# A change to a kernel

A Trainium2 kernel in raw Bass. Each change is traced through the code before it is run; then its result is given, and at the end why.

## The inputs

From the reference program:

~~~python
kernel_name = 'mk_seq_preln_d1_jaxref_r4_4fa99f'
~~~

The reference program's inputs, by name, type and shape:

~~~text
L0_attn_x: float32 [4, 512, 512]
L0_attn_W_in: float32 [512, 2368]
L0_attn_b_in: float32 [2368]
L0_attn_conv_w: float32 [4, 1, 1280]
L0_attn_conv_b: float32 [1280]
L0_attn_A_log: float32 [64]
L0_attn_dt_bias: float32 [64]
L0_attn_D_param: float32 [64]
L0_attn_norm_w: float32 [1024]
L0_attn_W_out: float32 [1024, 512]
L0_attn_b_out: float32 [512]
L0_ffn_gate_w: float32 [32, 512]
L0_ffn_gate_bias: float32 [32]
L0_ffn_w1: float32 [32, 512, 256]
L0_ffn_w2: float32 [32, 256, 512]
L0_ffn_w3: float32 [32, 512, 256]
L0_ffn_shared_gate: float32 [512, 512]
L0_ffn_shared_up: float32 [512, 512]
L0_ffn_shared_down: float32 [512, 512]
~~~

## The kernel

This version passes the check below. Parts that the changes do not touch are left out, as marked.

~~~python
from contextlib import ExitStack
from typing import Any, NamedTuple
import concourse.bass as bass
from concourse import mybir
ALU = mybir.AluOpType
ACT = mybir.ActivationFunctionType
AX = mybir.AxisListType
F32 = mybir.dt.float32
BF16 = mybir.dt.bfloat16
I32 = mybir.dt.int32
U32 = mybir.dt.uint32
P = 128
HID = 512
KH = HID // P
# ... lines 15 to 20 left out
HALO = TAPS - 1
# ... lines 22 to 24 left out
CHUNKS = TOKENS // P
# ... lines 26 to 38 left out
Z, X, XT = (1, 2), (7, 1, 6), (2, 0)
# ... lines 40 to 43 left out
EXPERTS = 32
# ... lines 45 to 53 left out
BATCH = 4
# ... lines 55 to 58 left out
NBUF = 8
# ... lines 60 to 66 left out
X2_AT = SG_AT + KH * FS
GWT_AT = X2_AT + BATCH * HID
GB_AT = GWT_AT + KH * EXPERTS
TURNED = 2
# ... lines 71 to 83 left out
class Early(NamedTuple):
    ident: Any
# ... lines 86 to 89 left out
    xn: Any
    win: Any
    xnT: Any
# ... lines 93 to 99 left out
    def sg(self):
        return self.part(SG_AT, KH * FS).rearrange("p (k f) -> p k f", k=KH)
    def x2i(self):
        return self.part(X2_AT, BATCH * HID).rearrange("p (c h) -> p c h", h=HID)
    def gwT(self):
        return self.part(GWT_AT, KH * EXPERTS).rearrange("p (k e) -> p k e", e=EXPERTS)
    def gbias(self):
        return self.part(GB_AT, EXPERTS)
    def gw(self):
        return self.xn[0:EXPERTS, :].rearrange("e (q k) -> e k q", k=KH)
# ... lines 110 to 116 left out
    def wait_ge(self, sem, value):
        self(sem, value)
class Chain:
    def __init__(self, eng, sem):
        self.eng, self.sem, self.k = eng, sem, 0
# ... lines 122 to 139 left out
def mamba_stage(nc, early, x, W_in, b_in, conv_w, conv_b, A_log, dt_bias, D_param, norm_w, W_out, b_out,
                cum_dram, ecum_dram, x2_dram, rows_dram, made_dram, gate_w, gate_bias, shared_gate):
    signals = []
    with ExitStack() as ctx:
        def sb(name, shape, dt=F32):
            return ctx.enter_context(nc.sbuf_tensor(name, shape, dt))
        def sem(name):
            signals.append(nc.alloc_semaphore(name=name))
            return signals[-1]
        def sems(name, n):
            return [sem(f"{name}{i}") for i in range(n)]
        bank = early.bank
        ident, tri, half_exp, eps, zeros = early.ident, early.tri, early.half_exp, early.eps, early.zeros
        xn, win = early.xn, early.win
# ... lines 154 to 174 left out
        xnT = sb("xnT", [P, 2, KH, HALO + P])
# ... lines 176 to 200 left out
        S = sb("S", [P, INNER])
# ... lines 202 to 217 left out
        xnT_ps = sem("xnT_ps"); dt_ps = sem("dt_ps"); bc_ps = sem("bc_ps"); z_ps = sems("z_ps", 2)
# ... lines 219 to 238 left out
        def _(sp):
# ... lines 240 to 249 left out
            def cum_out(n):
                if here(n):
                    wait(cumT_rd, n + 1)
                    for q in range(PIECES):
                        wait(cum_ld[q], 16 * (n - 1))
                    sp.dma_start(cum_dram[n % 2], cumT[:, :]).then_inc(cum_st, 16)
            def cum_back(n, q):
                if here(n):
                    wait(cum_st, 16 * (n + 1))
                    wait(diag_ps[q], n)
                    rows_of = cum_dram[n % 2].rearrange("(q h) l -> q (h l)", q=PIECES)
                    sp.dma_start(L[:, q].rearrange("p h l -> p (h l)"),
                                 rows_of[q:q + 1, :].to_broadcast([P, PH * P])).then_inc(cum_ld[q], 16)
            def ecum_out(n):
                if here(n) and carried(n):
                    wait(ecumT_rd, carries(n))
                    wait(ecx_ld, 16 * TH * (carries(n) - 1))
                    sp.dma_start(ecum_dram[n % 2], ecumT[:, :]).then_inc(ec_st, 16)
            def ecum_back(n):
                if here(n) and carried(n):
                    wait(ec_st, 16 * carries(n))
                    for h in range(2):
                        wait(off_ev[h], carries(n) - 1)
                    per_tile = ecum_dram[n % 2].rearrange("(t j) l -> j t l", j=TH)
                    for j in range(TH):
                        sp.dma_start(ecx[j * HD:(j + 1) * HD, :, :],
                                     per_tile[j:j + 1, :, :].to_broadcast([HD, KI, P])).then_inc(ecx_ld, 16)
            def load_next(n):
                if here(n) and here(n + 2):
                    wait(xn_rd, n + 1)
                    wait(xb_rd, n + 1)
                    load_x(n + 2)
            def store(n):
# ... lines 283 to 298 stand in the diff
                    sp.dma_start(rows_dram[2 * P * s:2 * P * (s + 1), :].rearrange("(p a) h -> p a h", a=2),
                                 zeros[:, :].unsqueeze(1).to_broadcast([P, 2, PITCH2])).then_inc(zero_st, 16)
            def clear_made(s):
# ... lines 302 to 307 stand in the diff
                wait(bc_ps, CHUNKS)
                wait(dt_ps, CHUNKS)
                for j in range(2):
                    wait(z_ps[j], CHUNKS)
                for g in range(XG):
                    wait(x_ps[g], CHUNKS)
                for c in range(BATCH):
                    wait(x2_st[c % 2], 16 * (c // 2 + 1))
                    sp.dma_start(early.x2i()[:, c, :], x2_rows[c, :, :]).then_inc(early_ld, 16)
                sp.dma_start(early.gbias(), gate_bias.rearrange("(a n) -> a n", a=1).to_broadcast([P, EXPERTS]))\
                    .then_inc(early_ld, 16)
# ... lines 319 to 326 stand in the diff
                sp.wait_ge(x2_st[p], 16 * (CHUNKS // 2))
            sp.wait_ge(zero_st, 16 * 2 * CHUNKS)
            sp.wait_ge(early_ld, 16 * 7)
        @block.gpsimd
        def _(pool):
            wait = Waits(pool)
            nc.gpsimd.memset(ident[:, :], 0.0).then_inc(pool_set, 1)
            nc.gpsimd.memset(tri[:, :], 1.0).then_inc(pool_set, 1)
            nc.gpsimd.memset(later[:, :], 1.0).then_inc(pool_set, 1)
            nc.gpsimd.memset(ones[:, :], 1.0).then_inc(consts, 1)
            nc.gpsimd.memset(half_exp[:, :], -0.5).then_inc(pool_set, 1)
            nc.gpsimd.memset(eps[:, 0:1], LN_EPS).then_inc(pool_set, 1)
            nc.gpsimd.memset(eps[:, 1:2], RMS_EPS).then_inc(pool_set, 1)
            pool.wait_ge(pool_set, 6)
            nc.gpsimd.affine_select(out=ident[:, :], in_=ident[:, :], compare_op=ALU.not_equal, fill=1.0,
# ... lines 342 to 381 left out
            def early_root():
                wait(e_var, 1)
                nc.gpsimd.tensor_tensor(early.rstd[:, 0:BATCH], early.mv[:, 0:BATCH, 1], eps[:, 0:1].to_broadcast([P, BATCH]),
                                        ALU.add).then_inc(e_add, 1)
                wait(e_add, 1)
                nc.gpsimd.tensor_tensor(early.rstd[:, 0:BATCH], early.rstd[:, 0:BATCH],
                                        half_exp[:, :].to_broadcast([P, BATCH]), ALU.pow).then_inc(e_root, 1)
            def step(s):
                residual(s)
                norm_root(s + 2)
                decay_state(s - 1)
                masked(s, 3)
                if s == CHUNKS:
                    early_root()
                rms_root(s - 1)
            for s in range(-3, CHUNKS + 4):
                step(s)
        @block.scalar
        def _(act):
# ... lines 401 to 420 left out
            def take_xnT(n):
                if here(n):
                    wait(xnT_ps, n + 1)
                    wait(dt_ps, n - 1)
                    wait(bc_ps, n - 1)
                    for j in range(2):
                        wait(z_ps[j], n - 1)
                    for g in range(XG):
                        wait(x_ps[g], n - 1)
                    halo = xnT[:, n % 2, :, 0:HALO]
                    if carried(n):
                        wait(xnT_rd, n)
                        nc.scalar.activation(halo, xnT[:, (n - 1) % 2, :, P:P + HALO], ACT.Copy)
                    else:
                        nc.scalar.activation(halo, ident[:, 0:KH * HALO].rearrange("p (k l) -> p k l", l=HALO),
                                             ACT.Copy, scale=0.0)
                    nc.scalar.activation(xnT[:, n % 2, :, HALO:HALO + P],
                                         bank[XNT][:, :].rearrange("p (k l) -> p k l", l=P), ACT.Copy)\
                        .then_inc(xnT_rd, 1)
# ... lines 440 to 472 left out
            def take_cum(n):
                if here(n):
# ... lines 475 to 477 left out
                    nc.scalar.activation(cum_s[:, n % 2, :], bank[CUM][:, 0:HEADS], ACT.Copy).then_inc(cums_rd, 1)
            def take_cumT(n):
                if here(n):
                    wait(cum_ps, n + 1)
                    wait(cum_st, 16 * n)
                    nc.scalar.activation(cumT[:, :], bank[CUM][0:HEADS, 3 * HEADS:3 * HEADS + P], ACT.Copy)\
# ... lines 484 to 508 left out
            def step(s):
                differences(s - 3, 1, 1)
                tanh_bc(s - 2)
                decays(s - 3, 1)
                differences(s - 3, 0, 1)
                tanh_x(s - 2, 1)
                decays(s - 3, 0)
                tanh_z(s - 2, 1)
                differences(s - 2, 2, 0)
                exp_dt(s - 1)
                differences(s - 2, 2, 1)
                differences(s - 2, 3, 0)
                decays(s - 2, 2)
                differences(s - 2, 3, 1)
                tanh_x(s - 1, 2)
                exp_cum(s - 1)
                tanh_z(s - 2, 0)
                decays(s - 2, 3)
                differences(s - 2, 0, 0)
                take_cumT(s - 1)
                square(s - 3, 1)
                take_cum(s - 1)
                take_xnT(s)
                tanh_x(s - 1, 0)
                differences(s - 2, 1, 0)
                exp_cumT(s - 1)
                square(s - 3, 0)
            for s in range(-3, CHUNKS + 4):
                step(s)
            for c in range(TURNED):
                wait(e_turn, c + 1)
                nc.scalar.activation(early.xnT[:, c], bank[1 + c][:, :].rearrange("p (k t) -> p k t", t=P),
                                     ACT.Copy).then_inc(e_xnT, 1)
        @block.vector
        def _(dve):
# ... lines 544 to 552 left out
            def normed(n):
                if here(n):
                    wait(rstd_rd, n + 1)
                    wait(var_rd, n + 1)
                    wait(xnT_ps, n)
                    nc.vector.tensor_scalar(xn[:, :], x_in[:, n % 2, :], mv[:, 0:1], rstd[:, 0:1],
# ... lines 559 to 648 left out
            def convolve_x(n, g):
                if here(n):
# ... lines 651 to 656 left out
                    convolve(n, cvx[:, n % 2, t0:t1, :], bank[X[g]][:, 0:(t1 - t0) * (P + HALO)], t0, t1 - t0)\
# ... lines 658 to 772 left out
            def head_gains():
                for t in range(KI):
                    ins = nc.vector.tensor_scalar(dD[:, t, :], ident[:, :], cols[:, D0 + t:D0 + t + 1], None, ALU.mult)
# ... lines 776 to 781 left out
            def early_stats():
                wait(early_ld, 16 * 7)
                for c in range(BATCH):
                    own.then(nc.vector.bn_stats(stat[:, :], early.x2i()[:, c, :]))
                    ins = nc.vector.bn_aggr(early.mv[:, c, :], stat[:, :])
# ... lines 787 to 789 left out
                nc.vector.memset(early.rows()[:, :, HID:PITCH2], 0.0).then_inc(e_pad, 1)
            def early_gate():
                wait(e_gw, 1)
                nc.vector.tensor_copy(early.gwT(), bank[4][:, 0:KH * EXPERTS].rearrange("p (k e) -> p k e", e=EXPERTS))\
                    .then_inc(e_gwT, 1)
            def early_normed():
                wait(e_root, 1)
                for c in range(BATCH):
                    nc.vector.tensor_scalar(early.rows()[:, c, 0:HID], early.x2i()[:, c, :], early.mv[:, c, 0:1],
                                            early.rstd[:, c:c + 1], ALU.subtract, ALU.mult).then_inc(e_xn, 1)
            def step(s):
                out_rows(s - 3)
                carried_y(s - 2, 1)
                take_z(s - 1, 0)
                add_diag(s - 2, 1)
                take_bs(s - 1)
                steplen(s)
                gate_y(s - 2, 1)
                if s == CHUNKS + 1:
                    early_stats()
                convolve_x(s, 2)
                if s + 1 > 0:
                    stats(s + 1)
                silu_x(s - 1, 1)
                convolve_x(s, 0)
                silu_x(s - 1, 2)
                add_diag(s - 2, 0)
                take_z(s, 1)
                if s + 1 > 0:
                    normed(s + 1)
                mask_cb(s - 1)
                gate_y(s - 2, 0)
                add_state(s - 2, 0)
                scale_x(s - 1, 1)
                convolve_x(s, 1)
                convolve_bc(s)
                masked(s - 1, 2)
                silu_z(s - 1, 1)
                add_state(s - 2, 1)
                decay_weights(s)
                sum_squares(s - 2)
                silu_bc(s)
                silu_x(s, 0)
                decay_x(s - 1, 0)
                dt_in(s + 1)
                decay_x(s - 1, 1)
                silu_z(s - 1, 0)
                masked(s - 1, 1)
                carried_y(s - 1, 0)
                if s == CHUNKS + 1:
                    early_gate()
                mean_square(s - 2)
                if s == CHUNKS + 1:
                    early_normed()
                scale_x(s - 1, 0)
                masked(s - 1, 0)
# ... lines 846 to 849 left out
            for s in range(-3, CHUNKS + 4):
                step(s)
        @block.tensor
        def _(pe):
# ... lines 854 to 856 left out
            nc.tensor.transpose(bank[0][:, 0:ROWS], rows[:, :], ident[0:ROWS, 0:ROWS])
            pe.wait_ge(drow_rd, 1)
            nc.tensor.transpose(bank[0][:, D0:D0 + KI], drow[:, :], ident[0:KI, 0:KI]).then_inc(cols_ps, 1)
            pe.wait_ge(vset, 1)
            xd_flat = xd[:, :, :, :].rearrange("p a h c -> p a (h c)")
            def turn_xn(n):
                if here(n):
# ... lines 864 to 866 left out
                    for k in range(KH):
                        ins = nc.tensor.transpose(bank[XNT][:, k * P:(k + 1) * P], xn[:, k * P:(k + 1) * P], ident[:, :])
                    ins.then_inc(xnT_ps, 1)
            def project_dt(n):
                if here(n):
# ... lines 872 to 875 left out
                    for k in range(KH):
                        ins = nc.tensor.matmul(bank[DT][:, 0:HEADS], xnT[:, n % 2, k, HALO:HALO + P],
                                               win[:, k, DT0:PROJ], start=(k == 0), stop=(k == KH - 1))
                    ins.then_inc(dt_ps, 1)
            def project(n, into, c0, tiles, halo):
                wide = P + halo
                for t in range(tiles):
                    for k in range(KH):
                        ins = nc.tensor.matmul(into[:, t * wide:(t + 1) * wide],
                                               win[:, k, c0 + t * P:c0 + (t + 1) * P],
                                               xnT[:, n % 2, k, HALO - halo:HALO + P],
                                               start=(k == 0), stop=(k == KH - 1))
# ... lines 888 to 909 left out
            def project_x(n, g):
                if here(n):
# ... lines 912 to 920 left out
                    project(n, bank[X[g]], X0 + GROUP[g] * P, GROUP[g + 1] - GROUP[g], HALO).then_inc(x_ps[g], 1)
# ... lines 922 to 931 left out
            def bc_products(n):
                if here(n):
# ... lines 934 to 936 left out
                    if kept(n):
                        ins = nc.tensor.transpose(bank[CB][:, P:2 * P], bt[:, :], ident[:, :])
# ... lines 939 to 1009 left out
            def turn_x(n, h):
                if here(n):
# ... lines 1012 to 1019 left out
                    for k in range(4 * h, 4 * h + 4):
                        ins = nc.tensor.transpose(bank[XT[h]][:, (k % 4) * P:(k % 4 + 1) * P], cvx[:, n % 2, k, :],
                                                  ident[:, :])
# ... lines 1023 to 1030 left out
            def step(s):
                turn_x(s - 1, 1)
                turn_xn(s + 1)
                project_bc(s)
                state(s - 2, 1)
                project_out(s - 2, 0)
                project_dt(s + 1)
                project_z(s, 0)
                diagonal(s - 1, 2)
                turn_x(s - 1, 0)
                diagonal(s - 1, 3)
                bc_products(s)
                sum_columns(s - 2)
                carry(s - 1, 0)
                project_out(s - 2, 1)
                state(s - 1, 0)
                carry(s - 1, 1)
                project_x(s + 1, 2)
                project_x(s + 1, 0)
                diagonal(s - 1, 0)
                cumulate(s + 1)
                diagonal(s - 1, 1)
                project_z(s + 1, 1)
                project_x(s + 1, 1)
            def early_turns():
                for c in range(TURNED):
                    wait(e_xn, c + 1)
                    for k in range(KH):
                        ins = nc.tensor.transpose(bank[1 + c][:, k * P:(k + 1) * P],
                                                  early.rows()[:, c, 0:HID].rearrange("p (q k) -> p k q", k=KH)[:, k, :],
                                                  ident[:, :])
                    ins.then_inc(e_turn, 1)
                wait(e_gwT, 1)
                wait(vpe2_rd, CHUNKS)
# ... lines 1065 to 1072 stand in the diff
                    ins = nc.tensor.transpose(bank[4][:, k * EXPERTS:(k + 1) * EXPERTS], early.gw()[:, k, :],
                                              ident[0:EXPERTS, 0:EXPERTS])
                ins.then_inc(e_gw, 1)
            for s in range(-3, CHUNKS + 4):
                if s == CHUNKS + 1:
                    early_gate()
                step(s)
            early_turns()
    nc.clear_and_free_semaphores(signals)
    nc.all_engine_barrier()
def moe_stage(nc, early, x2_dram, rows_dram, made_dram, w1, w2, w3, shared_up, shared_down, out):
    with ExitStack() as ctx:
        def sb(name, shape, dt=F32):
            return ctx.enter_context(nc.sbuf_tensor(name, shape, dt))
        def sem(name):
            return ctx.enter_context(nc.semaphore(name))
        def sems(name, n):
            return [sem(f"{name}{i}") for i in range(n)]
        bank = early.bank
        ident, tri_f, half_exp, eps, zeros = early.ident, early.tri, early.half_exp, early.eps, early.zeros
        gbias, sg, gwT, xn, mv, rstd = early.gbias(), early.sg(), early.gwT(), early.rows(), early.mv, early.rstd
# ... lines 1094 to 1099 stand in the diff
        first_f = sb("first_f", [P, BATCH, EXPERTS])
        goes_on = sb("goes_on", [P, BATCH, EXPERTS])
        kth = sb("kth", [P, TOPK, BATCH * EXPERTS])
        su = sb("su", [P, KH, FS])
        sd = sb("sd", [P, KS, HID])
        bx = sb("bx", [P, 4, HID])
        xnT_m = sb("m_xnT", [P, XT_SLOTS - TURNED, KH, P])
        stat = sb("m_stat", [P, BATCH, 6])
        vpe = sb("m_vpe", [P, BATCH])
        tg = sb("tg", [P, 2, KS * P])
        hT = sb("hT", [P, 2, KS, P])
        tl = sb("tl", [P, BATCH, EXPERTS])
        score = sb("score", [P, BATCH, EXPERTS])
        sc = sb("sc", [P, BATCH, EXPERTS])
# ... lines 1114 to 1132 left out
        part = early.xn[:, :].rearrange("p (k e) -> p k e", k=TOPK)
        place = sb("place", [P, TOPK, BATCH])
        token_i = sb("token_i", [P, CHUNKS], I32)
        rowno_i = sb("rowno_i", [P, EXPERTS], I32)
        rowno = sb("rowno", [P, EXPERTS])
        choice = sb("choice", [P, TOPK])
        match = sb("match", [P, 2, TOPK])
        found = sb("found", [P, 2])
        dest = sb("dest", [P, 4], U32)
        row_of = sb("row_of", [P, CHUNKS, TOPK], U32)
        wk = sb("wk", [P, CHUNKS, TOPK])
        w1s = sb("w1s", [P, NBUF, KH, F])
        w3s = sb("w3s", [P, NBUF, KH, F])
        w2s = sb("w2s", [P, NBUF, KF, HID])
        te = tg[:, 1, 0:F]
        ae = tg[:, 1, F:2 * F]
        def hTe(e):
            return hT[:, 1, KF * (e % 2):KF * (e % 2) + KF, :]
        def xnT(c):
            slot = c % XT_SLOTS
            return early.xnT[:, slot] if slot < TURNED else xnT_m[:, slot - TURNED]
        def x2c(c):
            m = c - BATCH
            tile = (w1s, w3s, w2s)[m % 6 // 2]
            return tile[:, 6 + m // 6].rearrange("p a f -> p (a f)")[:, m % 2 * HID:(m % 2 + 1) * HID]
        def rows_of(c, n):
            if c < XN:
                return xn[:, c:c + n, :]
            tile, m = (w1s, w3s)[(c - XN) // 3], (c - XN) % 3
            flat = tile[:, 4:6].rearrange("p a k f -> p (a k f)")
            return flat[:, m * PITCH2:(m + n) * PITCH2].rearrange("p (c h) -> p c h", h=PITCH2)
        def base_row(i):
            tile = (w3s, w2s)[i % 4 // 2]
            return tile[:, i // 4].rearrange("p a f -> p (a f)")[:, i % 2 * HID:(i % 2 + 1) * HID]
        def xe(e):
            return xn[:, e % 4, 0:HID]
        def tail(e):
            return xn[:, e % 4, HID:HID + TOPK]
        def ob(e):
            return xn[:, 4 + e % 4, 0:HID]
        def xeT(e):
            return xnT_m[:, 4 + e % 2]
        def got(i):
            return w1s[:, 2 * (i % 4):2 * (i % 4) + 2].rearrange("p a k f -> p (a k f)")
        sh_ld = sem("sh_ld"); dest_rd = sem("dest_rd")
        x_ld = sems("mx_ld", BATCHES); bx_ld = sems("bx_ld", 4); bx_st = sems("bx_st", 4)
        sc_st = sem("sc_st"); base_ld = sems("base_ld", 4); fin_st = sem("fin_st"); w_ld = sems("w_ld", NBUF); xe_ld = sems("xe_ld", 4)
# ... lines 1180 to 1186 stand in the diff
        rstd_rd = sem("m_rstd_rd")
        xn_rd = sem("m_xn_rd"); xnT_rd = sem("m_xnT_rd"); tl_rd = sem("tl_rd"); tg_rd = sem("tg_rd")
        xeT_rd = sem("xeT_rd"); te_rd = sem("te_rd"); ob_rd = sem("ob_rd")
        block = ctx.enter_context(nc.Block())
        x2_rows = x2_dram.rearrange("(c p) h -> c p h", p=P)
        slot_rows = rows_dram.rearrange("(e p) h -> e p h", p=P)
        made_rows = made_dram.rearrange("(c p k) h -> c p (k h)", p=P, k=TOPK)
        out_rows = out.rearrange("(c p) h -> c p h", p=P)
        def all_scattered(on):
            on.wait_ge(sc_st, 16 * TOPK * CHUNKS)
        def stored(on, u):
            if u >= 0:
                on.wait_ge(bx_st[u % 4], 16 * (u // 4 + 1))
# ... lines 1200 to 1202 left out
        def _(sp):
# ... lines 1204 to 1207 left out
            def load_in(e):
                for dst, src in ((w1s, w1), (w3s, w3)):
                    sp.dma_start(dst[:, e % NBUF], src[e].rearrange("(p k) f -> p k f", k=KH)).then_inc(w_ld[e % NBUF], 16)
            def load_out(e):
                sp.dma_start(w2s[:, e % NBUF], w2[e].rearrange("(k p) f -> p k f", p=P)).then_inc(w_ld[e % NBUF], 16)
# ... lines 1213 to 1230 left out
            sp.dma_start(su[:, :, :], shared_up.rearrange("(p k) f -> p k f", k=KH)).then_inc(sh_ld, 16)
# ... lines 1232 to 1247 left out
            def load_slots(e):
# ... lines 1249 to 1253 left out
                sp.dma_start(xn[:, e % 4, :], slot_rows[e, :, :]).then_inc(xe_ld[e % 4], 16)
# ... lines 1255 to 1260 left out
            for e in range(EXPERTS):
                if e + NBUF < EXPERTS:
                    on.wait_ge(gue_ps, e + 1)
                    load_in(e + NBUF)
                if e + 4 < EXPERTS:
                    load_slots(e + 4)
                if 0 < e <= EXPERTS - NBUF:
                    on.wait_ge(dne_ps, e)
                    load_out(e - 1 + NBUF)
                if 0 <= e - (EXPERTS - NBUF + 2) < 4:
                    done = e - (EXPERTS - NBUF + 2)
                    on.wait_ge(dne_ps, EXPERTS - NBUF + done + 1)
# ... lines 1273 to 1324 left out
            for e in range(EXPERTS):
                on.wait_ge(dest_rd, e + 1)
                on.wait_ge(ob_rd, e + 1)
                nc.gpsimd.indirect_dma_start(
                    out=made_dram, out_offset=bass.IndirectOffsetOnAxis(ap=dest[:, e % 4:e % 4 + 1], axis=0),
                    in_=ob(e), in_offset=None, bounds_check=TOKENS * TOPK - 1,
                    oob_is_err=False).then_inc(ob_st[e % 4], 16)
        @block.scalar
        def _(act):
            on = Waits(act)
            def take_xnT(c):
                on.wait_ge(xnT_ps, c + 1 - TURNED)
                if c >= XT_SLOTS:
# ... lines 1338 to 1343 stand in the diff
                nc.scalar.activation(tl[:, :, :], bank[6][:, 0:BATCH * EXPERTS].rearrange("p (j e) -> p j e", e=EXPERTS),
                                     ACT.Tanh, scale=0.5).then_inc(tl_rd, 1)
            def tanh_gate(c):
                on.wait_ge(g_ps, c + 1)
                on.wait_ge(h_rd, c - 1)
                nc.scalar.activation(tg[:, c % 2, :], bank[gate_bank(c)][:, :], ACT.Tanh, scale=0.5).then_inc(tg_rd, 1)
# ... lines 1350 to 1374 stand in the diff
            def turn_expert(e):
                on.wait_ge(xeT_ps, e + 1)
                on.wait_ge(gu_ps, 8)
                on.wait_ge(gue_ps, e - 1)
                nc.scalar.activation(xeT(e), bank[XET[e % 2]][:, :].rearrange("p (k t) -> p k t", t=P), ACT.Copy)\
                    .then_inc(xeT_rd, 1)
            def made(e):
                on.wait_ge(dne_ps, e + 1)
                if e >= 4:
                    on.wait_ge(ob_st[e % 4], 16 * (e // 4))
                nc.scalar.activation(ob(e), bank[DNE[e % 2]][:, :], ACT.Copy).then_inc(ob_rd, 1)
            def tanh_expert(e):
                on.wait_ge(gue_ps, e + 1)
# ... lines 1388 to 1401 left out
        @block.vector
        def _(dve):
            on = Waits(dve)
            own = Chain(dve, v_own)
            flat = "p j e -> p (j e)"
            def spread_of(b):
                on.wait_ge(x_ld[b], 16 * BATCH)
                on.wait_ge(rstd_rd, b - 1)
                for j in range(BATCH):
                    ins = nc.vector.bn_stats(stat[:, j, :], x2c(BATCH * b + j))
                own.then(ins)
                for j in range(BATCH):
                    ins = nc.vector.bn_aggr(mv[:, BATCH * b + j, :], stat[:, j, :])
# ... lines 1415 to 1421 stand in the diff
            def over_batch(ap):
                return ap.unsqueeze(1).to_broadcast([P, BATCH] + list(ap.shape[1:]))
            def over_last(ap, n):
                return ap.unsqueeze(len(ap.shape)).to_broadcast(list(ap.shape) + [n])
            def choose_groups(b):
                on.wait_ge(tl_rd, b + 1)
                own.then(nc.vector.tensor_scalar(score[:, :, :], tl[:, :, :], 0.5, 0.5, ALU.mult, ALU.add))
                own.then(nc.vector.tensor_tensor(sc[:, :, :], score[:, :, :], over_batch(gbias), ALU.add))
                for j in range(BATCH):
                    for g in range(GROUPS):
                        ins = nc.vector.max(top8[:, j, g, :], sc[:, j, g * GE:(g + 1) * GE])
                own.then(ins)
                own.then(nc.vector.tensor_tensor(gsum[:, :, :], top8[:, :, :, 0], top8[:, :, :, 1], ALU.add))
# ... lines 1435 to 1440 left out
                own.then(nc.vector.tensor_reduce(rank[:, :, :], above[:, :, :, :], AX.X, ALU.add))
# ... lines 1442 to 1445 left out
            def choose_experts(b):
# ... lines 1447 to 1452 left out
                nc.vector.tensor_reduce(need[:, :], gt[:, :, :], AX.X, ALU.add)
# ... lines 1454 to 1458 left out
                on.wait_ge(cnt_ps, b)
                nc.vector.tensor_tensor(sel[:, :, :], gt[:, :, :], eq[:, :, :], ALU.add).then_inc(sel_rd, 1)
                on.wait_ge(sel_rd, b + 1)
            def choose_weights(b):
# ... lines 1463 to 1466 left out
                own.then(nc.vector.tensor_reduce(wsum[:, :], wt[:, :, :], AX.X, ALU.add))
# ... lines 1468 to 1473 left out
            def place_slots(b):
# ... lines 1475 to 1478 left out
                on.wait_ge(cnt_ps, b + 1)
# ... lines 1480 to 1489 left out
                own.then(nc.vector.tensor_reduce(place[:, :, :], part[:, :, :].rearrange("p k (j e) -> p k j e", e=EXPERTS),
                                                 AX.X, ALU.add))
# ... lines 1492 to 1501 left out
                own.then(nc.vector.tensor_reduce(by_token(wk), pick[:, :, :].rearrange("p k (j e) -> p k j e", e=EXPERTS),
                                                 AX.X, ALU.add))
            def gated(c):
                p = c % 2
                on.wait_ge(tg_rd, c + 1)
                own.then(nc.vector.scalar_tensor_tensor(out=tg[:, p, :], in0=tg[:, p, :], scalar=1.0,
                                                        in1=bank[gate_bank(c)][:, :], op0=ALU.add, op1=ALU.mult))
                on.wait_ge(gu_ps, c + 1)
                on.wait_ge(dn_ps, c - 1)
                nc.vector.scalar_tensor_tensor(out=hT[:, p].rearrange("p k t -> p (k t)"), in0=tg[:, p, :],
                                               scalar=0.5, in1=bank[up_bank(c)][:, :], op0=ALU.mult, op1=ALU.mult)\
                    .then_inc(h_rd, 1)
            def add_down(c):
                on.wait_ge(dn_ps, c + 1)
# ... lines 1516 to 1521 stand in the diff
            nc.vector.memset(goes_on[:, :, :], 1.0).then_inc(v_set, 1)
            for k in range(TOPK):
                nc.vector.memset(kth[:, k, :], k + 1.0).then_inc(v_set, 1)
                nc.vector.memset(choice[:, k:k + 1], float(k - FAR)).then_inc(v_set, 1)
            for c in (XN, XN + 3):
                nc.vector.memset(rows_of(c, 3)[:, :, HID:PITCH2], 0.0).then_inc(v_set, 1)
            dve.wait_ge(consts, 5)
# ... lines 1529 to 1537 stand in the diff
            choose_experts(0)
            choose_weights(0)
            gated(0)
            place_slots(0)
            gated(1)
            add_down(0)
            spread_of(2)
            normed(2)
            choose_groups(1)
            gated(2)
            choose_experts(1)
            choose_weights(1)
            add_down(1)
            place_slots(1)
# ... lines 1552 to 1573 left out
            def target(e):
# ... lines 1575 to 1580 left out
                own.then(nc.vector.tensor_reduce(found[:, p:p + 1], match[:, p, :], AX.X, ALU.add))
                nc.vector.tensor_scalar(dest[:, e % 4:e % 4 + 1], found[:, p:p + 1],
                                        xn[:, e % 4, TOKEN_AT:TOKEN_AT + 1], float(FAR), ALU.add, ALU.add)\
# ... lines 1584 to 1630 left out
        def _(pe):
            on = Waits(pe)
            def turn_xn(c):
                if c >= BATCH:
                    on.wait_ge(xn_rd, c + 1 - BATCH)
                if c > TURNED:
                    on.wait_ge(xnT_rd, c - TURNED)
                for k in range(KH):
                    ins = nc.tensor.transpose(bank[0][:, k * P:(k + 1) * P],
                                              rows_of(c, 1)[:, 0, 0:HID].rearrange("p (q k) -> p k q", k=KH)[:, k, :],
                                              ident[:, :])
                ins.then_inc(xnT_ps, 1)
            def logits(c):
                j = c % BATCH
# ... lines 1645 to 1654 stand in the diff
                wait_set()
                whole = BATCH * EXPERTS
                nc.tensor.matmul(bank[7][:, 0:EXPERTS], tri[:, :], sel[:, 0, :], start=True, stop=True,
                                 skip_group_check=True)
                for j in range(BATCH):
                    first = (j + 1) * EXPERTS
                    n = BATCH - j
                    nc.tensor.matmul(bank[7][:, first:first + n * EXPERTS].rearrange("p (a e) -> p a e", e=EXPERTS),
                                     ones[:, :], sel[:, j:j + 1, :].to_broadcast([P, n, EXPERTS]),
                                     start=(j == 0), stop=True, skip_group_check=True)
# ... lines 1665 to 1671 stand in the diff
                        ins = nc.tensor.matmul(bank[bank_no][:, f * P:(f + 1) * P], w[:, k, f * P:(f + 1) * P],
                                               xnT(c)[:, k, :], start=(k == 0), stop=(k == KH - 1))
                return ins
            def gate(c):
                on.wait_ge(xnT_rd, c + 1 - TURNED)
                if c == EARLY:
                    on.wait_ge(pre_rd, EARLY)
                    on.wait_ge(base_rd, BATCHES)
                elif c == EARLY + 1:
                    on.wait_ge(he_rd, EXPERTS)
                else:
                    on.wait_ge(h_rd, c - 1)
                half(gate_bank(c), sg, c).then_inc(g_ps, 1)
            def up(c):
                on.wait_ge(sh_ld, 32)
                half(up_bank(c), su, c).then_inc(gu_ps, 1)
            def down(c):
                on.wait_ge(h_rd, c + 1)
                if c < EARLY:
                    on.wait_ge(pre_rd, c)
                elif c < EARLY + 2:
                    on.wait_ge(ob_rd, EXPERTS - 1 + c - EARLY)
                else:
                    on.wait_ge(comb_rd, ORDER.index(c - 2) + 1)
                for f in range(KS):
                    ins = nc.tensor.matmul(bank[down_bank(c)][:, :], hT[:, c % 2, f, :], sd[:, f, :],
                                           start=(f == 0), stop=(f == KS - 1))
                ins.then_inc(dn_ps, 1)
            turn_xn(2)
            gate(0)
            logits(2)
            turn_xn(3)
# ... lines 1704 to 1709 stand in the diff
            up(1)
            count(0)
            logits(5)
            turn_xn(6)
            down(0)
            logits(6)
            turn_xn(7)
# ... lines 1717 to 1722 stand in the diff
            down(1)
            logits(9)
            turn_xn(10)
            count(1)
            gate(3)
            logits(10)
            turn_xn(11)
# ... lines 1730 to 1735 stand in the diff
            turn_xn(13)
            count(2)
            up(4)
            logits(13)
            turn_xn(14)
            down(3)
            logits(14)
# ... lines 1743 to 1750 stand in the diff
            down(5)
            for c in range(7, EARLY):
                gate(c)
                up(c)
                if c < EARLY - 1:
                    down(c - 1)
            def turn_expert(e):
                on.wait_ge(xe_ld[e % 4], 16 * (e // 4 + 1))
                on.wait_ge(xeT_rd, e - 1)
                on.wait_ge(xnT_rd, CHUNKS - TURNED)
                on.wait_ge(tl_rd, BATCHES)
                for k in range(KH):
                    ins = nc.tensor.transpose(bank[XET[e % 2]][:, k * P:(k + 1) * P],
                                              xe(e).rearrange("p (q k) -> p k q", k=KH)[:, k, :],
                                              ident[:, :])
                ins.then_inc(xeT_ps, 1)
            def gates_expert(e):
                on.wait_ge(w_ld[e % NBUF], 48 * (e // NBUF + 1))
# ... lines 1769 to 1771 left out
                for b, w in ((0, w1s), (F, w3s)):
                    for f in range(KF):
                        for k in range(KH):
                            ins = nc.tensor.matmul(bank[GUE[e % 2]][:, b + f * P:b + (f + 1) * P],
                                                   w[:, e % NBUF, k, f * P:(f + 1) * P], xeT(e)[:, k, :],
                                                   start=(k == 0), stop=(k == KH - 1))
                ins.then_inc(gue_ps, 1)
            def down_expert(e):
                on.wait_ge(he_rd, e + 1)
                on.wait_ge(ob_rd, e - 1)
                for f in range(KF):
                    ins = nc.tensor.matmul(bank[DNE[e % 2]][:, :], hTe(e)[:, f, :], w2s[:, e % NBUF, f, :],
                                           start=(f == 0), stop=(f == KF - 1))
                ins.then_inc(dne_ps, 1)
            down(EARLY - 2)
            turn_expert(0)
            down(EARLY - 1)
# ... lines 1789 to 1797 left out
            for c in range(EARLY + 1, CHUNKS):
                gate(c)
                up(c)
                down(c - 1)
            down(CHUNKS - 1)
def build(nc, x, W_in, b_in, conv_w, conv_b, A_log, dt_bias, D_param, norm_w, W_out, b_out,
# ... lines 1804 to 1809 left out
    with ExitStack() as ctx:
        def sb(name, shape):
            return ctx.enter_context(nc.sbuf_tensor(name, shape, F32))
        early = Early(ident=sb("ident", [P, P]), tri=sb("tri", [P, P]), half_exp=sb("half_exp", [P, 1]),
                      eps=sb("eps", [P, 2]), zeros=sb("zeros", [P, PITCH2]), xn=sb("xn", [P, HID]),
                      win=sb("win", [P, KH, PROJ]),
                      xnT=sb("first_xnT", [P, TURNED, KH, P]), mv=sb("m_mv", [P, CHUNKS, 2]), rstd=sb("m_rstd", [P, CHUNKS]),
                      bank=[ctx.enter_context(nc.psum_tensor(f"bank{i}", [P, 512], F32)) for i in range(8)])
        mamba_stage(nc, early, x, W_in, b_in, conv_w, conv_b, A_log, dt_bias, D_param, norm_w, W_out, b_out,
                    cum_dram, ecum_dram, x2_dram, rows_dram, made_dram, gate_w, gate_bias, shared_gate)
        moe_stage(nc, early, x2_dram, rows_dram, made_dram, w1, w2, w3, shared_up, shared_down, out)
# ... lines 1821 to 1839 left out
~~~

## The check

Each version is built for the chip and then run in the instruction-level simulator with its race detector on. The run must end, and the outputs must be finite and agree with the reference within bounds. A version can fail by a data race, a semaphore race, a deadlock, NaN or inf, wrong values, a read of memory that it has not written, or a refusal by the build. The simulator fills memory that was never written with NaN and refuses most reads of bytes that still belong to an earlier tile.

## Change 1, to the kernel above

~~~diff
--- before.py
+++ after.py
@@ -283,16 +283,6 @@
                 if here(n):
                     wait(x2_rd, n + 1)
                     sp.dma_start(x2_rows[n, :, :], x2o[:, n % 2, :]).then_inc(x2_st[n % 2], 16)
-            def step(s):
-                cum_back(s - 1, 2)
-                cum_back(s - 1, 3)
-                store(s - 3)
-                load_next(s - 1)
-                cum_back(s - 1, 0)
-                cum_back(s - 1, 1)
-                cum_out(s)
-                ecum_back(s - 1)
-                ecum_out(s)
             def clear_rows(s):
                 if here(s):
                     wait(zero_set, 1)
@@ -302,6 +292,18 @@
                 if here(s):
                     sp.dma_start(made_rows[s, :, :].rearrange("p (k h) -> p k h", h=HID),
                                  zeros[:, 0:HID].unsqueeze(1).to_broadcast([P, TOPK, HID])).then_inc(zero_st, 16)
+            def step(s):
+                cum_back(s - 1, 2)
+                cum_back(s - 1, 3)
+                store(s - 3)
+                load_next(s - 1)
+                clear_rows(s)
+                clear_made(s)
+                cum_back(s - 1, 0)
+                cum_back(s - 1, 1)
+                cum_out(s)
+                ecum_back(s - 1)
+                ecum_out(s)
             def load_early():
                 wait(xnT_ps, CHUNKS)
                 sp.dma_start(early.xn[0:EXPERTS, :], gate_w).then_inc(early_ld, 16)
@@ -319,8 +321,6 @@
                 sp.dma_start(early.sg(), shared_gate.rearrange("(p k) f -> p k f", k=KH)).then_inc(early_ld, 16)
             for s in range(-3, CHUNKS + 4):
                 step(s)
-                clear_rows(s)
-                clear_made(s)
                 if s == CHUNKS:
                     load_early()
             for p in range(2):
@@ -1065,8 +1065,8 @@
                 for c in range(TURNED):
                     wait(e_xnT, c + 1)
                     for k in range(KH):
-                        nc.tensor.matmul(bank[6][:, c * EXPERTS:(c + 1) * EXPERTS], early.xnT[:, c, k, :],
-                                         early.gwT()[:, k, :], start=(k == 0), stop=(k == KH - 1))
+                        nc.tensor.matmul(bank[6][k * EXPERTS:(k + 1) * EXPERTS, c * P:(c + 1) * P],
+                                         early.gwT()[:, k, :], early.xnT[:, c, k, :], start=True, stop=True)
             def early_gate():
                 wait(early_ld, 16 * 7)
                 for k in range(KH):
@@ -1094,6 +1094,8 @@
         tri = sb("m_tri", [P, P], BF16)
         ones = sb("m_ones", [P, P], BF16)
         low = sb("low", [P, GROUPS, GROUPS])
+        stack = sb("stack", [P, EXPERTS])
+        parts = early.xn
         spare_i = sb("spare_i", [P, 1], I32)
         spare_f = sb("spare_f", [P, 1])
         first_i = sb("first_i", [P, BATCH, EXPERTS], I32)
@@ -1180,7 +1182,7 @@
         ob_st = sems("ob_st", 4); got_ld = sems("got_ld", 4)
         g_set = sem("g_set"); consts = sem("mconsts")
         v_set = sem("v_set"); v_own = sem("mv_own"); g_own = sem("mg_own")
-        xnT_ps = sem("m_xnT_ps"); lg_ps = sem("lg_ps"); cnt_ps = sem("cnt_ps"); g_ps = sem("g_ps"); gu_ps = sem("gu_ps")
+        xnT_ps = sem("m_xnT_ps"); part_ps = sem("part_ps"); part_rd = sem("part_rd"); lg_ps = sem("lg_ps"); cnt_ps = sem("cnt_ps"); g_ps = sem("g_ps"); gu_ps = sem("gu_ps")
         dn_ps = sem("dn_ps"); xeT_ps = sem("xeT_ps"); gue_ps = sem("gue_ps"); dne_ps = sem("dne_ps")
         var_rd = sem("m_var_rd"); sel_rd = sem("sel_rd"); base_rd = sem("base_rd"); place_rd = sem("place_rd")
         h_rd = sem("h_rd"); pre_rd = sem("pre_rd"); he_rd = sem("he_rd"); comb_rd = sem("comb_rd")
@@ -1338,6 +1340,10 @@
                     on.wait_ge(gu_ps, c - XT_SLOTS + 1)
                 nc.scalar.activation(xnT(c), bank[0][:, :].rearrange("p (k t) -> p k t", t=P),
                                      ACT.Copy).then_inc(xnT_rd, 1)
+            def take_parts(b):
+                on.wait_ge(part_ps, b + 1)
+                on.wait_ge(lg_ps, b)
+                nc.scalar.activation(parts[:, :], bank[6][:, :], ACT.Copy).then_inc(part_rd, 1)
             def tanh_logits(b):
                 on.wait_ge(lg_ps, b + 1)
                 on.wait_ge(sel_rd, b)
@@ -1350,25 +1356,29 @@
             take_xnT(2)
             tanh_gate(0)
             take_xnT(3)
+            take_parts(0)
+            take_xnT(4)
             tanh_logits(0)
-            take_xnT(4)
             tanh_gate(1)
             take_xnT(5)
             take_xnT(6)
             take_xnT(7)
             tanh_gate(2)
+            take_parts(1)
+            take_xnT(8)
             tanh_logits(1)
-            take_xnT(8)
             take_xnT(9)
             take_xnT(10)
             tanh_gate(3)
             take_xnT(11)
+            take_parts(2)
             tanh_logits(2)
             take_xnT(12)
             tanh_gate(4)
             take_xnT(13)
             take_xnT(14)
             take_xnT(15)
+            take_parts(3)
             tanh_logits(3)
             for c in range(5, EARLY):
                 tanh_gate(c)
@@ -1415,7 +1425,7 @@
                 ins.then_inc(var_rd, 1)
             def normed(b):
                 on.wait_ge(rstd_rd, b)
-                on.wait_ge(v_set, 12)
+                on.wait_ge(v_set, 13)
                 for c in range(BATCH * b, BATCH * b + BATCH):
                     nc.vector.tensor_scalar(rows_of(c, 1)[:, 0, 0:HID], x2c(c), mv[:, c, 0:1], rstd[:, c:c + 1],
                                             ALU.subtract, ALU.mult).then_inc(xn_rd, 1)
@@ -1516,6 +1526,8 @@
                 loaded(on, c)
                 nc.vector.tensor_tensor(bx[:, c % 4, :], bank[down_bank(c)][:, :], bx[:, c % 4, :], ALU.add)\
                     .then_inc(pre_rd, 1)
+            nc.vector.tensor_reduce(stack[:, :], ident[:, :].rearrange("p (k e) -> p e k", e=EXPERTS), AX.X, ALU.add)\
+                .then_inc(v_set, 1)
             nc.vector.tensor_copy(tri[:, :], tri_f[:, :]).then_inc(v_set, 1)
             nc.vector.memset(ones[:, :], 1.0).then_inc(v_set, 1)
             nc.vector.memset(base[:, :], 0.0).then_inc(v_set, 1)
@@ -1529,9 +1541,9 @@
             nc.vector.tensor_copy(spare_f[:, :], spare_i[:, :]).then_inc(v_set, 1)
             nc.vector.tensor_copy(first_f[:, :, :], first_i[:, :, :]).then_inc(v_set, 1)
             nc.vector.tensor_copy(rowno[:, :], rowno_i[:, :]).then_inc(v_set, 1)
-            dve.wait_ge(v_set, 17)
+            dve.wait_ge(v_set, 18)
             nc.vector.memset(goes_on[:, :, 0:1], 0.0).then_inc(v_set, 1)
-            dve.wait_ge(v_set, 18)
+            dve.wait_ge(v_set, 19)
             spread_of(1)
             normed(1)
             choose_groups(0)
@@ -1645,10 +1657,17 @@
                 on.wait_ge(xnT_rd, c + 1 - TURNED)
                 on.wait_ge(tl_rd, c // BATCH)
                 for k in range(KH):
-                    ins = nc.tensor.matmul(bank[6][:, j * EXPERTS:(j + 1) * EXPERTS], xnT(c)[:, k, :], gwT[:, k, :],
-                                           start=(k == 0), stop=(k == KH - 1))
+                    ins = nc.tensor.matmul(bank[6][k * EXPERTS:(k + 1) * EXPERTS, j * P:(j + 1) * P], gwT[:, k, :],
+                                           xnT(c)[:, k, :], start=True, stop=True)
                 if j == BATCH - 1:
-                    ins.then_inc(lg_ps, 1)
+                    ins.then_inc(part_ps, 1)
+            def add_parts(b):
+                on.wait_ge(part_rd, b + 1)
+                wait_set()
+                for j in range(BATCH):
+                    ins = nc.tensor.matmul(bank[6][:, j * EXPERTS:(j + 1) * EXPERTS], parts[:, j * P:(j + 1) * P],
+                                           stack[:, :], start=True, stop=True)
+                ins.then_inc(lg_ps, 1)
             def count(b):
                 on.wait_ge(sel_rd, b + 1)
                 on.wait_ge(base_rd, b)
@@ -1665,7 +1684,7 @@
                 nc.tensor.matmul(bank[7][:, EXPERTS:whole], tri[:, :], sel[:, 1:, :].rearrange("p j e -> p (j e)"),
                                  start=False, stop=True, skip_group_check=True).then_inc(cnt_ps, 1)
             def wait_set():
-                on.wait_ge(v_set, 18)
+                on.wait_ge(v_set, 19)
             def half(bank_no, w, c):
                 for f in range(KS):
                     for k in range(KH):
@@ -1704,6 +1723,7 @@
             up(0)
             logits(3)
             turn_xn(4)
+            add_parts(0)
             gate(1)
             logits(4)
             turn_xn(5)
@@ -1717,6 +1737,7 @@
             gate(2)
             logits(7)
             turn_xn(8)
+            add_parts(1)
             up(2)
             logits(8)
             turn_xn(9)
@@ -1730,6 +1751,7 @@
             up(3)
             logits(11)
             down(2)
+            add_parts(2)
             turn_xn(12)
             gate(4)
             logits(12)
@@ -1743,8 +1765,9 @@
             turn_xn(15)
             gate(5)
             logits(15)
+            down(4)
+            add_parts(3)
             up(5)
-            down(4)
             gate(6)
             count(3)
             up(6)
~~~

### Trace

1. Hunks in order.
 - SP: `clear_rows(s)` and `clear_made(s)` move inside `step(s)`, after `load_next`. They touch `zero_set` and `zero_st`.
 - `early_turns`: the bank 6 output becomes partitions 32k..32k+31, columns c*128.., with gwT stationary and start=True for each k.
 - `moe_stage`: new SBUF `stack` [128,32], and `parts = early.xn`.
 - New semaphores `part_ps`, `part_rd`.
 - ACT: new `take_parts(b)` copies bank 6 to `parts`. Calls are placed before `tanh_logits(b)`, and `take_xnT(4)` and `take_xnT(8)` now precede the tanh.
 - DVE: one more `v_set` increment. Thresholds 12/17/18 become 13/18/19.
 - PE: `logits` writes stacked partials and the last of a batch increments `part_ps`. `add_parts(b)` increments `lg_ps`. `down(4)` moves ahead of `up(5)`.

2. SP move. The wait totals are `16 * 2 * CHUNKS` for `zero_st`, and each `here(s)` trip still issues both clears. The only wait printed for them, `wait(zero_set, 1)`, was already met at s = 0, one trip position later. Nothing in `step` consumes the clears. The count is unchanged.

3. Operand legality of the partial products. K = 128, M = 32, N = 128, and output partitions start at 0, 32, 64, 96, which are the column-tile starts that the Trainium skill's TensorE page permits. The output is 128 fp32 columns, inside one 2 KiB bank. On PSUM, the skill says a starting matmul clears bits over the bank and only the quadrants written, and clears no data. Each partial is start=True with no later accumulation, so earlier partials keep their data. In `early_turns`, c = 0, 1 fill columns 0..255; `logits(2)` and `logits(3)` fill 256..511. All of bank 6 is written before the full read in `take_parts(0)`.

4. Arithmetic. `stack[p,e]` sums `ident[p, 32k+e]` over four k, so it is 1 where p % 32 = e. `add_parts` computes `parts[:, j*P:(j+1)*P]`.T @ `stack`, giving [token, expert] with the four partials summed. The layout matches what `tanh_logits` reads from bank 6 columns 0..127. `stack` is ready because `wait_set()` waits for 19. The DVE count rises by the one reduce: 18 before the `goes_on` column memset, 19 after it. `normed` at 13 runs after the wait for 19, so it is covered.

5. Bank 6 hand-offs. `take_parts(b)` waits `part_ps >= b+1`; `add_parts(b)` waits `part_rd >= b+1`; `tanh_logits(b)` waits `lg_ps >= b+1`; `logits(4)` waits `tl_rd >= 1`. Each cross-engine change of user on the bank is ordered, so there is no bank collision.

6. Is there a cycle in the new orders? b = 0: PE runs `logits(3)`, `turn_xn(4)` (needs `xn_rd` 1 and `xnT_rd` 2), `add_parts(0)`; ACT runs `take_xnT(3)`, `take_parts(0)`, `take_xnT(4)`, tanh. It closes. b = 1: `turn_xn(8)` needs `xn_rd >= 5`, from `normed(2)` after `gated(1)` and `add_down(0)`, whose inputs `up(1)` and `down(0)` are earlier on PE, with `tanh_gate(1)` earlier on ACT. b = 2: `down(2)` needs `h_rd` 3 and `pre_rd` 2, both from DVE work before `place_slots(1)`. b = 3: `down(4)` now stands before `add_parts(3)` and needs `h_rd` 5 and `pre_rd` 4. The DVE order after `place_slots(1)` is left out, so whether `gated(4)` precedes `choose_groups(3)` cannot be settled here.

7. Who else owns the bytes of `parts`? The moe stage has `part = early.xn[:, :].rearrange("p (k e) -> p k e", k=TOPK)`. That is all 512 columns of `early.xn`, the same bytes under another name. `place_slots(b)` on DVE reads them in `tensor_reduce(place[:, :, :], part[...], AX.X, ALU.add)`, after they are filled in lines not printed. The new ACT writer therefore shares a buffer with `place_slots`.

8. Direction one: can `place_slots(0)` overwrite `parts` before `add_parts(0)` reads it? `choose_groups(0)` waits `tl_rd >= 1`, which follows `lg_ps` 1, which is the completion of `add_parts(0)`. `place_slots(0)` is later on DVE. Safe.

9. Direction two: can `take_parts(1)` write while `place_slots(0)` still uses `part`? Its waits are `part_ps >= 2` and `lg_ps >= 1`. `lg_ps` 1 is `add_parts(0)`, long before. `part_ps` 2 comes from `logits(7)`. The PE list before it is `up(1)`, `count(0)`, `logits(5)`, `turn_xn(6)`, `down(0)`, `logits(6)`, `turn_xn(7)`, `gate(2)`, `logits(7)`. Their strongest waits:
 - `count(0)`: `sel_rd >= 1`, from `choose_experts(0)`; `base_rd >= 0`.
 - `down(0)`: `h_rd >= 1`, from `gated(0)`; `pre_rd >= 0`.
 - `turn_xn(7)`: `xn_rd >= 4`, from `normed(1)`.
 - `gate(2)`: `h_rd >= 1`.
 - `logits(7)`: `xnT_rd >= 6`, `tl_rd >= 1`.

 DVE order is `choose_experts(0)`, `choose_weights(0)`, `gated(0)`, `place_slots(0)`, `gated(1)`. None of the waits reaches past `gated(0)`.

10. Could ACT itself be held instead? Before `take_parts(1)` it runs `take_xnT(5)`, `(6)`, `(7)` and `tanh_gate(2)`. The last waits `g_ps >= 3` and `h_rd >= 1`, again `gated(0)`. The `XT_SLOTS` wait is on `gu_ps`, a PE count for an `up` already issued. `turn_xn(8)` does wait for `normed(2)`, later than `place_slots(0)`, but it stands after `logits(7)` on PE, and `take_parts(1)` does not wait for it. So ACT writes all of `early.xn` with nothing ordering it after the DVE reduce of `part`.

11. Later trips. `take_parts(2)` waits `part_ps >= 3` from `logits(11)`. `count(1)` before it needs `base_rd` 1, and `tanh_gate(3)` and `gate(3)` need `h_rd` 2, from `gated(1)`. `place_slots(1)` comes after `gated(2)`, `choose_weights(1)` and `add_down(1)`, so that pair is open too. The `take_parts(3)` pair depends on omitted DVE lines.

12. Weighing. The partial-sum arithmetic, PSUM placement, `v_set` counts and printed semaphore cycles hold. The b = 3 order is unproven either way, and it would be met after the b = 1 conflict. The earliest fault is ACT's `take_parts(1)` writing `early.xn` unordered against DVE's `place_slots(0)` use of `part`. If left undetected it could corrupt slot positions or logits, but the race detector should report the pair first. The forecast is a data race.

Verdict before the run: it fails with a data race (chance of passing: 6 in 100).

### Result

The version failed with a data race.

~~~text
RaceCondition: Single-core race (core 0)
WRITE(xn) without proper synchronization with prior op READ(xn) which is DVE instruction #1467, but this WRITE is only synchronized with DVE instructions through #1458.
Prior Instruction I-10518 : DVE TensorReduce out=[dt.float32@place_set:[[16, 128], [1, 16]]] in=[dt.float32@xn_set:[[512, 128], [32, 16], [1, 32]]] op=AluOpType.add axis=AxisListType.X  update:S[mv_own]++1
Current Instruction I-10063 : ACT Activation wait:S[part_ps]>=2 out=[dt.float32@xn_set:[[512, 128], [1, 512]]] in=[dt.float32@bank6_set:[[512, 128], [1, 512]], 0, 1, 0] func=ActivationFunctionType.Copy  update:S[part_rd]++1
~~~

## Trying a fix

Steps 9 and 10 found this fault: I-10063 is `take_parts(1)` waiting `part_ps` >= 2, and DVE #1467, I-10518, is the `place` reduce of `place_slots(0)`, while ordering reaches only #1458. A repair must release `early.xn` after each `place_slots`, which also closes step 11's later pairs.

~~~diff
--- before.py
+++ after.py
@@ -1184,4 +1184,5 @@
         v_set = sem("v_set"); v_own = sem("mv_own"); g_own = sem("mg_own")
         xnT_ps = sem("m_xnT_ps"); part_ps = sem("part_ps"); part_rd = sem("part_rd"); lg_ps = sem("lg_ps"); cnt_ps = sem("cnt_ps"); g_ps = sem("g_ps"); gu_ps = sem("gu_ps")
+        part_free = sem("part_free")
         dn_ps = sem("dn_ps"); xeT_ps = sem("xeT_ps"); gue_ps = sem("gue_ps"); dne_ps = sem("dne_ps")
         var_rd = sem("m_var_rd"); sel_rd = sem("sel_rd"); base_rd = sem("base_rd"); place_rd = sem("place_rd")
@@ -1343,4 +1344,5 @@
             def take_parts(b):
                 on.wait_ge(part_ps, b + 1)
+                on.wait_ge(part_free, b)
                 on.wait_ge(lg_ps, b)
                 nc.scalar.activation(parts[:, :], bank[6][:, :], ACT.Copy).then_inc(part_rd, 1)
@@ -1510,6 +1512,7 @@
                     ins = nc.vector.tensor_copy(at[:, :, TOKEN_AT:TOKEN_AT + 1], token_i[:, c:c + n].unsqueeze(2))
                 ins.then_inc(place_rd, 1)
-                own.then(nc.vector.tensor_reduce(by_token(wk), pick[:, :, :].rearrange("p k (j e) -> p k j e", e=EXPERTS),
-                                                 AX.X, ALU.add))
+                nc.vector.tensor_reduce(by_token(wk), pick[:, :, :].rearrange("p k (j e) -> p k j e", e=EXPERTS),
+                                        AX.X, ALU.add).then_inc(part_free, 1)
+                on.wait_ge(part_free, b + 1)
             def gated(c):
                 p = c % 2
~~~

The last reduce of `place_slots(b)` raises `part_free`, and the next `take_parts` waits for it, so the `place` reduce is ordered first. DVE keeps a completion wait on the `wk` reduce. For b = 1 and 2 the PE and ACT work needed by `place_slots` is issued earlier. The b = 3 order rests on left-out DVE lines: a `gated(5)` before `place_slots(2)` would deadlock. One more semaphore is also spent. A pass is likely. Chance of passing: 80 in 100.

The patched version passed the check.

The run confirms that the wait closes the reported race and that no deadlock follows, b = 3 included; the patched version was not run on a chip. The patch cures the fault with real order. It gives up the overlap of `take_parts(b)` with the end of `place_slots(b - 1)`, the `wk` reduce included. Idle bytes outside `early.xn` for `parts` would avoid that wait, so a release of `early.xn` is one repair and not, as the try's "must" has it, the only one. That the replaced `own.then` waits for completion is a guess at left-out lines of `Chain`.

## Why change 1 failed

The deciding rule is the message's: a write must be synchronized with the prior read of the same bytes, whatever name each side uses for them. Before the change, ACT's printed lines wrote nothing into `early.xn` here, so DVE's use of `part` met no such writer.

The Trainium skill's architecture page calls unsynchronized concurrent access to the same memory a real hazard, so wrong placements or logits are possible on a chip; not run.

The trace in hindsight. Steps 7, 9 and 10 decided it and hold: the shared bytes, then the reach of the waits on PE and on ACT. Step 11's `count(1)` entry leaves out `sel_rd >= 2`, which reaches `choose_experts(1)`, still before `place_slots(1)`, so its second open pair stands; the patched version orders that pair by `part_free` 2. The doubt in steps 6 and 11 about b = 3 rested on left-out DVE lines. The patched version leaves `down(4)`, `add_parts(3)` unchanged, makes `take_parts(3)` wait for `place_slots(2)` and passes, so neither order deadlocks in the simulator. Step 10's `XT_SLOTS` remark used a constant that is not printed, and step 2 relied on the left-out writer of `zero_set`: the pass shows that this wait is met without a deadlock, not that it was already met at s = 0.

To carry over. When a change gives a scratch role to an existing buffer, list every other name over those bytes, and for each later write by another engine follow its waits to the last instruction they reach, comparing that with the last use before it, read or write: here a read, one batch back.
